# Decoder layer with gated slot attention, cross attention and routed experts

A Trainium2 kernel in raw Bass, and a series of changes to it. Each change is traced through the code, then its result is given.

The kernel sends 32 chunks of 128 tokens through gated attention, cross attention and a top-two router, then runs eight experts over groups of 256 stored rows. In `over_chunks` each engine but the sync engine has its own `step` list, in which `run(lag, work)` applies a stage to the chunk that lies `lag` steps back. Matrix results go to eight PSUM banks; a row of `turns` lists the users of one bank in order, and `bank_left` makes the tensor engine wait until the earlier users have been read. Between engines, counting semaphores order everything: a stage for chunk n usually waits for a count of n + 1. During chunk 0 the context products borrow the banks `values`, `p_cols`, `x_cols` and `read`, and the Vector engine copies them to `v_all`, raising `v_made` twice per batch.

## The inputs

The reference program's inputs, by name, type and shape:

~~~text
x: float32 [8, 512, 256]
ctx_1024: float32 [8, 64, 256]
itok_BxS_8_8191: int32 [8, 512]
itok_BxS2_1_8191: int32 [8, 64]
mask_BxSxS2_if1: int32 [8, 512, 64]
L0_attn_Wq: float32 [256, 256]
L0_attn_Wk: float32 [256, 256]
L0_attn_Wv: float32 [256, 256]
L0_attn_Wf: float32 [256, 256]
L0_attn_g_norm_w: float32 [64]
L0_attn_Wo: float32 [256, 256]
L0_xattn_W_q: float32 [256, 256]
L0_xattn_W_k: float32 [256, 256]
L0_xattn_W_v: float32 [256, 256]
L0_xattn_W_o: float32 [256, 256]
L0_ffn_Wr: float32 [256, 8]
L0_ffn_W1: float32 [8, 256, 1024]
L0_ffn_W3: float32 [8, 256, 1024]
L0_ffn_W2: float32 [8, 1024, 256]
~~~

## The kernel

This version passes the check below. Parts that the changes do not touch are left out, as marked.

~~~python
from contextlib import ExitStack
import concourse.bass as bass
import numpy as np
from concourse import mybir
ALU = mybir.AluOpType
ACT = mybir.ActivationFunctionType
AX = mybir.AxisListType
F32 = mybir.dt.float32
I32 = mybir.dt.int32
U32 = mybir.dt.uint32
F32R = mybir.dt.float32r
BF16 = mybir.dt.bfloat16
P = 128
B, T, D = 8, 512, 256
NCH = B * T // P
CPB = T // P
KT = D // P
H, M = 4, 64
PAIRS1 = H // 2
GATE_NORM = 8.0
EPS = 1e-5
XH, XD, KL = 16, 16, 64
HPT = P // XD
PAIRS = XH // 2
VW = 2 * XD + 2
XSCALE = 1.0 / 4.0
HIDDEN = 1.0e38
E, F, TOPK = 8, 1024, 2
CAP = -(-B * T * TOPK * 5 // (4 * E))
SLOTS = E * CAP
GS = 256
GPE = CAP // GS
NG = E * GPE
GPL = 2 * GPE
FT = F // P
CLAMP = 10000.0
X2_LAG = 3
LAGS = 4
PARTS = 3
ONES_AT = KL
PLACES_AT = KL + PARTS
BIAS_ROWS = KL + PARTS + PARTS * PARTS
ROW = D + 2
SPARE = B * T
ROUTE_STEPS = 11
PIECES = 6
SLOPE = [float(v) for v in np.float32(2.0 ** (-8.0 / XH)) ** np.arange(1, XH + 1, dtype=np.float32)]
SKIPPED = float(4 * SLOTS)
def decoder_layer(nc, x, qpos, kpos, mask, ctx_t, wq, wk, wv, wf, gnorm, wo,
                  xwq_t, xwk_t, xwv_t, xwo_t, wr, w1, w3, w2, out):
    key_dram = nc.dram_tensor("key_biases", (3, B * XH, KL), BF16, kind="Internal").ap()
    query_dram = nc.dram_tensor("query_places", (NCH, PARTS * PARTS, P), BF16, kind="Internal").ap()
    xe_dram = nc.dram_tensor("expert_rows", (SLOTS, ROW), F32, kind="Internal").ap()
    ctx = ExitStack()
    with ctx:
        def sb(name, shape, dt=F32):
            return ctx.enter_context(nc.sbuf_tensor(name, shape, dt))
        def sem(name):
            return ctx.enter_context(nc.semaphore(name))
# ... lines 60 to 64 left out
        def setup(name, shape, dt=F32):
            return before_experts.enter_context(nc.sbuf_tensor(name, shape, dt))
# ... lines 67 to 80 left out
        def part1(name, shape, dt=F32):
            return tiles1.enter_context(nc.sbuf_tensor(name, shape, dt))
# ... lines 83 to 164 left out
        about = sb("about", [P, 2, 2, 2])
        token = [[sb(f"token{i}{a}", [P, 1], U32) for a in range(2)] for i in range(2)]
        xe_t = [sb(f"xe_t_{part}", [P, 2, KT, GS], F32R) for part in ("hi", "lo")]
        h_a, h_f = sb("h_a", [P, 2, GS]), sb("h_f", [P, 2, GS])
        h_t = [sb(f"h_t_{part}", [P, 2, FT, GS], F32R) for part in ("hi", "lo")]
        y_s = sb("y_s", [P, 2, 2, D])
        banks = ctx.enter_context(nc.psum_tensor("banks", [P, 8 * 512], F32))
        bank = [banks[:, i * 512:(i + 1) * 512] for i in range(8)]
        turns = [
            [("counts", 4), ("e_cols0", 2), ("read", 0)],
            [("xo_cols", 3), ("qk", 0), ("scores0", 0), ("mix0", 0)],
            [("f_cols", 0), ("decay_cols", 0), ("scores1", 0), ("mix1", 0)],
            [("vf", 0), ("ks_cols", 0), ("logits", 0), ("r_cols", 3)],
            [("o_cols", 1), ("values", 2), ("sums", 0)],
            [("x_scores0", 2), ("p_cols", 0)],
            [("x_scores1", 2), ("gates", 0), ("y", 1), ("e_cols1", 2), ("xq", 1)],
            [("r_logits", 4), ("xy", 3), ("x_cols", 1)],
        ]
        tile = {t: bank[i][:, :] for i, turn in enumerate(turns) for t, _ in turn}
        KEYS_AT = ("x_cols", "read")
        VALUES_AT = ("values", "p_cols", "x_cols", "read")
        x_scores_all = banks[:, 5 * 512:7 * 512].rearrange("p (h k) -> p h k", h=XH)
        two_banks = banks[:, 512:3 * 512].rearrange("p (i c) -> p i c", i=2)[:, :, 0:D].rearrange("p i (m t) -> p i m t", m=2)
        consts_made, w_landed, ctx_landed, zeros_sent = sem("consts_made"), sem("w_landed"), sem("ctx_landed"), sem("zeros_sent")
        vf_landed, qk_landed, chunk_consts = sem("vf_landed"), sem("qk_landed"), sem("chunk_consts")
        consts_step = sem("consts_step")
# ... lines 191 to 197 left out
        def sems(names):
            return [sem(t) for t in names.split()]
# ... lines 200 to 220 left out
        left = dict(f_cols=f_cols_ok, qk=qk_ok, vf=g_ok, gates=gates_ok, decay_cols=h_ok, ks_cols=ks_ok, sums=z_ok,
                    scores0=a_ok, scores1=a_ok, logits=lg_ok, p_cols=p_ok, mix0=mix_ok, mix1=mix_ok, read=bo_ok, o_cols=o_ok, y=x1_ok,
                    x_cols=query_rows_ok, xq=xq_ok, x_scores0=sc_ok, x_scores1=sc_ok, e_cols0=et_ok, e_cols1=et_ok,
                    values=xo_ok, xo_cols=xot_ok, xy=x2_ok, r_cols=r_cols_ok, r_logits=rlg_ok, counts=taken_ok)
        sent = [sem(f"sent{i}") for i in range(4)]
        raw_landed = [sem(f"raw_landed{m}") for m in range(3)]
        w_hi_ok, w_lo_ok, xe_hi_ok, h_hi_ok, h_lo_ok = sems("w_hi_ok w_lo_ok xe_hi_ok h_hi_ok h_lo_ok")
        xe_landed = [sem(f"xe_landed{i}") for i in range(2)]
        xet_mm, xet_ok, up_mm, silu_ok, gated_ok, dn_mm, y_ok = sems("xet_mm xet_ok up_mm silu_ok gated_ok dn_mm y_ok")
        about_ok, added, held = sem("about_ok"), sem("added"), sem("held")
        x2_stored = [sem(f"x2_stored{i}") for i in range(2)]
        spare_stored = sem("spare_stored")
        def over_chunks(step, behind=None):
            def at(b, c):
                def run(lag, work):
                    n = b * CPB + c - lag
                    if 0 <= n < NCH:
                        work(n, (c - lag) % CPB, b + (c - lag) // CPB)
                return run
            for s in range(NCH):
                step(at(s // CPB, s % CPB))
            for c in range(LAGS):
                step(at(B, c))
                if behind is not None:
                    behind(c)
        def bank_left(pe, name, n):
            turn = next(t for t in turns if name in [x for x, _ in t])
            i = [x for x, _ in turn].index(name)
            lag = turn[i][1]
            for j, (other, other_lag) in enumerate(turn):
                m = n + lag - other_lag - (1 if j >= i else 0)
                if isinstance(n, int):
                    m = min(m, NCH - 1)
                    if m >= 0:
                        pe.wait_ge(left[other], m + 1)
                elif j == (i - 1) % len(turn):
                    pe.wait_ge(left[other], m + 1)
        def over_groups(eng, step):
            for j in range(GPL):
                step(0, j)
# ... lines 261 to 270 left out
        def later(n, k):
            return not isinstance(n, int) or n >= k
        def is_last(n, last):
            return isinstance(n, int) and n == last
        CONSTS = 11 + XH
        W_LOADS = 7 + B
        CHUNK_CONSTS = 9
# ... lines 278 to 281 left out
        def _(sp):
            def feat(w):
                return w.rearrange("(k p) n -> p k n", p=P)
            def load_x(n, c):
                sp.dma_start(xin[:, c, :], x_rows[bass.ds(n * P, P), :]).then_inc(x_landed[c], 16)
# ... lines 287 to 302 left out
            def empty_rows(j):
                if j == 0:
                    sp.wait_ge(consts_made, 3)
                    sp.dma_start(out[SPARE:SPARE + P, :], empty[:, 0:D]).then_inc(spare_stored, 16)
                rows = xe_dram[j * SLOTS // 4:(j + 1) * SLOTS // 4, :].rearrange("(r p) d -> p r d", p=P)
                sp.dma_start(rows, empty[:, :].rearrange("p (r d) -> p r d", r=1).to_broadcast([P, SLOTS // P // 4, ROW]))\
                  .then_inc(zeros_sent, 16)
            def load_expert(e):
                for m, (w, tiles) in enumerate(((w1, KT), (w3, KT), (w2, FT))):
                    sp.dma_start(raw[m][:, :, :].rearrange("p i n -> p (i n)").rearrange("p (k n) -> p k n", k=tiles),
                                 w[bass.ds(e, 1), :, :].rearrange("a (k p) n -> p (a k) n", p=P))\
                      .then_inc(raw_landed[m], 16)
# ... lines 315 to 319 left out
            def load_places(n):
                if later(n, 1):
                    sp.wait_ge(xs_mm, n)
                sp.dma_start(query_rows[PLACES_AT:BIAS_ROWS, :], query_dram[bass.ds(n, 1), :, :].rearrange("a r t -> (a r) t"))\
                  .then_inc(places_landed, 16)
            def key_biases():
                sp.wait_ge(consts_step, CONSTS)
                for j in range(PARTS):
                    sp.wait_ge(sl_step, 3 * j + 3)
                    rows = slice(PLACES_AT + j * PARTS, PLACES_AT + (j + 1) * PARTS)
                    sp.dma_start(key_rows[rows, :, :], sl_wide[0:PARTS, j, :, :]).then_inc(sl_landed, 16)
                sp.wait_ge(kb_step, 9)
                sp.dma_start(key_dram.rearrange("i p k -> p i k"), kb_part[:, :, :]).then_inc(parts_stored, 16)
                sp.wait_ge(qp_step, 7)
                for j in range(PARTS):
                    sp.dma_start(query_dram[:, j * PARTS:(j + 1) * PARTS, :], qp_part[0:NCH, :, :]).then_inc(parts_stored, 16)
                sp.wait_ge(parts_stored, 64)
                load_key_rows(0)
                load_places(0)
            def store_x2(n, par):
                sp.wait_ge(x2_ok, n + 1)
                sp.dma_start(out[bass.ds(n * P, P), :], x2[:, par, :]).then_inc(x2_stored[par], 16)
            def step(b, c, x_on=True):
                s = b * CPB + c
                if x_on:
                    nxt = (c + 1) % 4
                    if later(s, 3):
                        sp.wait_ge(x1_ok, s - 2)
                    sp.dma_start(xin[:, nxt, :], x_rows[bass.ds((s + 1) * P, P), :]).then_inc(x_landed[nxt], 16)
                if later(s, 2):
                    sp.wait_ge(hid_ok, s - 1)
                sp.dma_start(mask_i[:, c % 2, :], mask_rows[bass.ds(s * P, P), :]).then_inc(mask_landed[c % 2], 16)
                if later(s, 2):
                    load_places(s - 1)
                if c == 1 and later(b, 1):
                    load_key_rows(b)
                if later(s, X2_LAG):
                    store_x2(s - X2_LAG, (c - X2_LAG) % 2)
            for c in range(2 * CPB):
                step(c // CPB, c % CPB)
                if c == 0:
                    key_biases()
                if c < 4:
                    empty_rows(c)
            sp.wait_ge(ctx_mm, 1 + B // 2)
            sp.wait_ge(sl_landed, 16 * PARTS)
            load_expert(0)
            for s in range(2 * CPB, NCH):
                step(s // CPB, s % CPB, s < NCH - 1)
            load_places(NCH - 1)
            for n in range(NCH - X2_LAG, NCH):
                store_x2(n, n % 2)
            def load_group(g, par):
                sp.dma_start(xe[:, par, :, :], xe_dram[bass.ds(g * GS, GS), :].rearrange("(a p) d -> p a d", p=P))\
                  .then_inc(xe_landed[par], 16)
            for i in range(4):
                sp.wait_ge(sent[i], 16 * NCH // 2)
            for g in range(2):
                load_group(g, g)
            def group(d, j):
                g, par = d * GPL + j, j % 2
                if not isinstance(g, int) or g + 2 < NG:
                    sp.wait_ge(xet_mm, g + 1)
                    sp.wait_ge(about_ok, g + 1)
                    load_group(g + 2, par)
                if j % GPE == 0 and not (isinstance(d, int) and 2 * d + j // GPE == E - 1):
# ... lines 386 to 390 left out
        def _(pool):
# ... lines 392 to 395 left out
            pool.iota(token_no[:, :], [[P, NCH]], base=0, channel_multiplier=1,
                      allow_small_or_imprecise_dtypes=True).then_inc(consts_made, 1)
            def hold(i):
                return pool.tensor_tensor(idle_g[:, i:i + 1], half[:, 0:1], half[:, 0:1], ALU.add)
            def power(n, var, rstd, ready, done, used):
# ... lines 401 to 404 left out
            def f_power(n, c, b):
                power(n, f_var, f_rstd, f_vared, f_rstded, f_normed)
# ... lines 407 to 456 left out
            def x_power(n, c, b):
                power(n, x_var, x_rstd, x_vared, x_rstded, x_normed)
            def r_power(n, c, b):
                power(n, r_var, r_rstd, r_vared, r_rstded, r_normed)
            def head_power(n, c, b):
                power(n, b_ms, b_rms, ms_ok, rms_ok, bw_ok)
            def keys(n, c, b):
                if c == 0:
# ... lines 465 to 468 left out
                    for h in range(KT):
                        pool.tensor_tensor(
# ... lines 471 to 474 left out
                            ALU.mult).then_inc(kbd_ok, 1)
            def values(n, c, b):
                if c == 0:
                    if later(n, 1):
                        pool.wait_ge(av_mm, n)
                    else:
                        pool.wait_ge(v_made, 2 * B)
                    pool.tensor_copy(v_bd[:, :, :].rearrange("p j n -> p (j n)"),
                                     v_all[:, bass.ds(b, 1), :, :].rearrange("p a j n -> p (a j n)"))\
# ... lines 484 to 487 left out
                    pool.wait_ge(x_cols_mm, n)
                hold(2)
                pool.tensor_scalar(hid[:, :], mask_i[:, c % 2, :], 0.0, -HIDDEN, ALU.is_equal, ALU.mult)\
                    .then_inc(hid_ok, 1)
            def send_rows(n, c, b):
                par = c % 2
                if not later(n, 1):
                    pool.wait_ge(zeros_sent, 64)
                pool.wait_ge(slots_ok, n + 1)
                hold(0)
                for k in range(2):
                    pool.indirect_dma_start(
                        out=xe_dram, out_offset=bass.IndirectOffsetOnAxis(ap=send[:, par, k:k + 1], axis=0),
                        in_=r_xn[:, par, k, :], in_offset=None, bounds_check=SLOTS - 1, oob_is_err=False)\
                        .then_inc(sent[2 * par + k], 16)
            def f_power_later(n, c, b):
                if later(n, 1):
                    f_power(n, c, b)
            def step(run):
                run(0, f_power_later)
                run(2, values)
                run(1, head_power)
                run(4, send_rows)
                run(1, keys)
                run(3, r_power)
                run(1, hidden_keys)
                run(1, x_power)
            over_chunks(step)
            for i in range(2):
                pool.wait_ge(x2_stored[i], 16 * NCH // 2)
            pool.wait_ge(spare_stored, 16)
            def add_rows(g, par):
                pool.wait_ge(y_ok, g + 1)
                for a in range(2):
                    if a or later(g, 1):
                        pool.wait_ge(added, g * 32 + a * 16)
                        pool.wait_ge(held, g * 2 + a)
                    hold(1).then_inc(held, 1)
                    pool.indirect_dma_start(
                        out=out, out_offset=bass.IndirectOffsetOnAxis(ap=token[par][a][:, :], axis=0),
                        in_=y_s[:, par, a, :], in_offset=None, compute_op=ALU.add).then_inc(added, 16)
            def group(d, j):
                add_rows(d * GPL + j, j % 2)
            over_groups(pool, group)
            pool.wait_ge(added, NG * 32)
        @block.scalar
        def _(act):
# ... lines 535 to 541 left out
            def two(t):
                return t.rearrange("p (k t) -> p k t", k=2)
            def f_columns(n, c, b):
                evacuate(n, f_xnt[:, :, :], two(tile["f_cols"][:, 0:D]), f_cols_mm, qk_mm, f_cols_ok)
            def x_columns(n, c, b):
                evacuate(n, x_xnt[:, :, :], two(tile["x_cols"][:, 0:D]), x_cols_mm, xq_mm, x_cols_ok)
                if later(n, 1):
                    act.wait_ge(xs_mm, n)
                else:
                    act.wait_ge(consts_step, CONSTS)
                act.activation(query_rows[0:KL, :], tile["x_cols"][0:KL, D:D + P], ACT.Copy).then_inc(query_rows_ok, 1)
            def r_columns(n, c, b):
                evacuate(n, r_xnt[:, :, :], two(tile["r_cols"][:, 0:D]), r_cols_mm, rlg_mm, r_cols_ok)
            def x_queries(n, c, b):
                evacuate(n, xq_t[:, :, :], two(tile["xq"][:, 0:D]), xq_mm, xs_mm, xq_ok, XSCALE)
            def o_columns(n, c, b):
                evacuate(n, o_t[:, :, :], two(tile["o_cols"][:, 0:D]), o_mm, y_mm, o_ok)
            def xo_columns(n, c, b):
                evacuate(n, xo_t[:, :, :], two(tile["xo_cols"][:, 0:D]), xot_mm, xy_mm, xot_ok)
# ... lines 561 to 580 left out
            def p_columns(n, c, b):
                evacuate(n, p_t[:, :, :], two(tile["p_cols"][:, 0:D]), p_mm, read_mm, p_ok)
# ... lines 583 to 603 left out
            def one_minus(n, c, b):
# ... lines 605 to 607 left out
                act.activation(one_less[:, :], g_s[:, c % 2, :], ACT.Exp, scale=1 / GATE_NORM).then_inc(less_ok, 1)
            def gates(n, c, b):
                act.wait_ge(gates_mm, n + 1)
                if later(n, 1):
# ... lines 612 to 619 left out
                act.activation(up[:, c % 2, :], grow, ACT.Exp, scale=1 / GATE_NORM).then_inc(gates_ok, 1)
            def softmax_exp(n, c, b):
                act.wait_ge(lgd_ok, n + 1)
                if later(n, 1):
                    act.wait_ge(bp_ok, n)
                    act.wait_ge(bsum_ok, n)
                act.activation(b_e[:, :, :], lg_d[:, :, :], ACT.Exp, scale=float(M) ** -0.5).then_inc(be_ok, 1)
            def squares(n, c, b):
                act.wait_ge(read_mm, n + 1)
                if later(n, 1):
# ... lines 630 to 632 left out
            def x_exp(n, c, b):
                act.wait_ge(sc_ok, n + 1)
                if later(n, 1):
                    act.wait_ge(et_mm, n)
                act.activation(ex[:, :, :], sc[:, :, :], ACT.Exp).then_inc(ex_ok, 1)
            def router_exp(n, c, b):
                act.wait_ge(gap_ok, n + 1)
                if later(n, 1):
                    act.wait_ge(slots_ok, n)
                act.activation(r_e[:, :], gap[:, :], ACT.Exp).then_inc(re_ok, 1)
            def step(run):
                run(0, f_columns)
                run(3, xo_columns)
                run(0, f_absolute)
                run(4, router_exp)
                run(0, qk_sigmoid)
                run(0, one_minus)
                run(0, gates)
                run(1, o_columns)
                run(2, x_exp)
                run(0, ks_columns)
                run(0, context_keys)
                run(2, e_columns)
                run(1, x_columns)
                run(0, softmax_exp)
                run(3, r_columns)
                run(0, p_columns)
                run(1, x_queries)
                run(0, squares)
            def split_weights(e, par, piece):
                m, i = piece // 2, piece % 2
                act.wait_ge(raw_landed[m], e * 16 + 16)
                act.activation(w_s[par][m][0][:, i, :], raw[m][:, i, :], ACT.Copy).then_inc(w_hi_ok, 1)
            def behind(c):
                if c < 3:
                    for piece in (2 * c, 2 * c + 1):
                        split_weights(0, 0, piece)
            over_chunks(step, behind)
            def columns(g, par):
                act.wait_ge(xet_mm, g + 1)
                if later(g, 2):
                    act.wait_ge(up_mm, (g - 1) * FT)
                act.activation(xe_t[0][:, par, :, :].rearrange("p k t -> p (k t)"), bank[0][:, :], ACT.Copy)\
                   .then_inc(xe_hi_ok, 1)
            def hidden_high(g, par, f):
                act.wait_ge(gated_ok, g * FT + f + 1)
                if f == 0 and later(g, 2):
# ... lines 680 to 702 left out
        def _(dve):
            dve.memset(tile["sums"], 0.0)
            for t in (*hk, *hv):
                dve.memset(t[:, :, :], 0.0).then_inc(halves_zeroed, 1)
            def hold():
                dve.memset(idle_v[:, :], 0.0)
            def statistics(n, src, st, mv, var, step_s, vared_s, rstded_s):
# ... lines 710 to 717 left out
            def norm(n, src, dst, mv, rstd, rstded_s, normed_s):
                dve.wait_ge(rstded_s, n + 1)
                dve.tensor_scalar(dst, src, mv[:, 0:1], rstd[:, 0:1], ALU.subtract, ALU.mult).then_inc(normed_s, 1)
            def wide(t, n):
                return t.rearrange("p (h a) -> p h a", a=1).to_broadcast([P, t.shape[1], n])
            def heads(t):
                return t.rearrange("p (h m) -> p h m", h=H)
            def two(t):
                return t.rearrange("p (k t) -> p k t", k=2)
# ... lines 727 to 734 left out
            def context_values(part):
                for b in range(part * B // 4, (part + 1) * B // 4):
                    dve.wait_ge(ctx_mm, 2 + b // 2)
                    dve.tensor_tensor(
                        v_all[:, b, :, 0:2 * XD].rearrange("p j (i d) -> p j i d", i=2),
                        tile[VALUES_AT[b // 2]][:, b % 2 * D:(b % 2 + 1) * D].rearrange("p (j i d) -> p j i d", j=PAIRS, i=2),
                        pair_of[:, :].rearrange("p (a i b) -> p a i b", a=1, b=1).to_broadcast([P, PAIRS, 2, XD]),
                        ALU.mult).then_inc(v_made, 1)
                    dve.tensor_copy(v_all[:, b, :, 2 * XD:VW],
                                    pair_of[:, :].rearrange("p (a i) -> p a i", a=1).to_broadcast([P, PAIRS, 2]))\
                       .then_inc(v_made, 1)
            def small_tables():
                dve.wait_ge(w_landed, W_LOADS * 16)
                for k in range(KT):
                    dve.tensor_scalar(wo_s[:, k, :], wo_raw[:, k, :], gn[:, 0:1], None, ALU.mult).then_inc(small_made, 1)
                dve.tensor_copy(qp[:, :], qp_i[:, :]).then_inc(qp_step, 1)
                dve.tensor_reduce(slope[:, :], slope_of[:, :, :].rearrange("p b h -> p (b h)"), AX.X, ALU.add).then_inc(kb_step, 1)
                dve.tensor_copy(kp[:, :], kp_i[:, :]).then_inc(kb_step, 1)
                dve.wait_ge(kb_step, 2)
                dve.tensor_reduce(kp_top[:, :], kp[:, :], AX.X, ALU.max).then_inc(kb_step, 1)
                dve.wait_ge(kb_step, 3)
                hold()
                dve.tensor_scalar(kb[:, 0, :], kp[:, :], kp_top[:, 0:1], slope[:, 0:1], ALU.subtract, ALU.mult).then_inc(kb_step, 1)
                for i in range(PARTS):
                    dve.wait_ge(kb_step, 4 + 2 * i)
                    dve.tensor_copy(kb_part[:, i, :], kb[:, i, :]).then_inc(kb_step, 1)
                    if i < 2:
                        dve.wait_ge(kb_step, 5 + 2 * i)
                        dve.tensor_tensor(kb[:, i + 1, :], kb[:, i, :], kb_part[:, i, :], ALU.subtract).then_inc(kb_step, 1)
                dve.wait_ge(qp_mm, 1)
                dve.tensor_copy(qp_row[0:NCH, 0, :], tile["xy"][0:NCH, 0:P]).then_inc(qp_step, 1)
                for i in range(PARTS):
                    dve.wait_ge(qp_step, 2 + 2 * i)
                    dve.tensor_copy(qp_part[0:NCH, i, :], qp_row[0:NCH, i, :]).then_inc(qp_step, 1)
                    if i < 2:
                        dve.wait_ge(qp_step, 3 + 2 * i)
                        dve.tensor_tensor(qp_row[0:NCH, i + 1, :], qp_row[0:NCH, i, :], qp_part[0:NCH, i, :], ALU.subtract)\
                           .then_inc(qp_step, 1)
            def f_statistics(n, c, b):
                dve.wait_ge(x_landed[c], (n - c) * 4 + 16)
                statistics(n, xin[:, c, :], f_st, f_mv, f_var, f_stats, f_vared, f_rstded)
# ... lines 776 to 825 left out
            def causal_scores(n, c, b):
                if later(n, 1):
                    dve.wait_ge(logits_mm, n)
                dve.wait_ge(scores_mm, n + 1)
                dve.tensor_tensor(a_s[:, :, :].rearrange("p (m i) t -> p i m t", i=2), two_banks, causal_h, ALU.mult)\
                   .then_inc(a_ok, 1)
# ... lines 832 to 847 left out
            def softmax_sum(n, c, b):
                dve.wait_ge(be_ok, n + 1)
                dve.tensor_reduce(b_sum[:, :], b_e[:, :, :], AX.X, ALU.add).then_inc(bsum_ok, 1)
                dve.wait_ge(bsum_ok, n + 1)
                dve.reciprocal(b_rec[:, :], b_sum[:, :]).then_inc(brec_ok, 1)
            def causal_mix(n, c, b):
                if later(n, 1):
                    dve.wait_ge(read_mm, n)
                dve.wait_ge(mix_mm, n + 1)
                dve.tensor_tensor(bt_s[:, :, :].rearrange("p (m i) t -> p i m t", i=2), two_banks, causal_h, ALU.mult)\
                   .then_inc(mix_ok, 1)
# ... lines 859 to 871 left out
            def head_weights(n, c, b):
                dve.wait_ge(rms_ok, n + 1)
                dve.tensor_tensor(b_w[:, :], b_rms[:, :], b_rec[:, :], ALU.mult).then_inc(bw_ok, 1)
# ... lines 875 to 957 left out
            def places(n, c, b):
                dve.wait_ge(cnt_mm, n + 1)
                if later(n, 1):
                    dve.wait_ge(taken_ok, n)
                dve.tensor_tensor(place[:, :], tile["counts"][:, 0:E], taken[:, :], ALU.add).then_inc(place_ok, 1)
                dve.wait_ge(place_ok, n + 1)
                dve.tensor_tensor(taken[:, :], tile["counts"][:, E:2 * E], taken[:, :], ALU.add).then_inc(taken_ok, 1)
                dve.tensor_tensor(place_h[:, :, :], hot[:, :, :],
                                  place[:, :].rearrange("p (a e) -> p a e", a=1).to_broadcast([P, 2, E]),
                                  ALU.mult).then_inc(route_step, 1)
                dve.tensor_scalar(base[:, :], top_f[:, :], float(CAP), None, ALU.mult).then_inc(route_step, 1)
                dve.wait_ge(re_ok, n + 1)
                dve.tensor_scalar(r_den[:, :], r_e[:, :], 1.0, 1e-12, ALU.add, ALU.add).then_inc(route_step, 1)
# ... lines 971 to 983 left out
            def f_norm_and_context(n, c, b):
                f_norm(n, c, b)
                if not later(n, 1):
                    double_context()
            def states_and_values(n, c, b):
                if not later(n, 1):
                    context_values(0)
                start_states(n, c, b)
            def sum_and_values(n, c, b):
                softmax_sum(n, c, b)
                if not later(n, 1):
                    for part in (2, 3):
                        context_values(part)
            def scores_and_context(n, c, b):
                causal_scores(n, c, b)
                if not later(n, 1):
                    context_values(1)
            def mix_and_tables(n, c, b):
                causal_mix(n, c, b)
                if not later(n, 1):
                    small_tables()
            def step(run):
                run(0, f_statistics)
                run(0, f_norm_and_context)
                run(1, end_states)
                run(1, head_squares)
                run(1, head_squares2)
                run(2, x_maximum)
                run(1, head_weights)
                run(1, head_outputs)
                run(2, x_less)
                run(4, top_two)
                run(0, log_gates)
                run(4, places)
                run(0, queries_keys)
                run(0, slot_values)
                run(3, residual2)
                run(0, states_and_values)
                run(3, r_statistics)
                run(1, residual1)
                run(1, x_statistics)
                run(0, scores_and_context)
                run(1, x_norm)
                run(3, r_norm)
                run(0, slot_logits)
                run(0, gate_probs)
                run(0, sum_and_values)
                run(2, x_denominators)
                run(2, x_outputs)
                run(0, mix_and_tables)
            def split_weights(e, par, piece):
                m, i = piece // 2, piece % 2
                dve.wait_ge(w_hi_ok, e * PIECES + piece + 1)
                hi, lo = w_s[par][m]
                dve.tensor_tensor(lo[:, i, :], raw[m][:, i, :], hi[:, i, :], ALU.subtract).then_inc(w_lo_ok, 1)
            def behind(c):
                if c < 3:
                    for piece in (2 * c, 2 * c + 1):
                        split_weights(0, 0, piece)
            over_chunks(step, behind)
            def columns(g, par):
                dve.wait_ge(xe_hi_ok, g + 1)
                if later(g, 2):
                    dve.wait_ge(up_mm, (g - 1) * FT)
                hi, lo = (t[:, par, :, :].rearrange("p k t -> p (k t)") for t in xe_t)
                dve.tensor_tensor(lo, bank[0][:, :], hi, ALU.subtract).then_inc(xet_ok, 1)
            def gated(g, par, f):
                n = g * FT + f
                dve.wait_ge(silu_ok, n + 1)
# ... lines 1053 to 1062 left out
            def results(g, par):
                dve.wait_ge(dn_mm, g + 1)
                if later(g, 2):
                    dve.wait_ge(added, (g - 1) * 32)
                dve.wait_ge(about_ok, g + 1)
                for a in range(2):
                    dve.tensor_copy(token[par][a][:, :], about[:, par, a, 0:1])
# ... lines 1070 to 1073 left out
            def read_about(g, par):
                if later(g, 2):
                    dve.wait_ge(y_ok, g - 1)
                dve.wait_ge(xe_landed[par], (g - par) * 8 + 16)
                dve.tensor_copy(about[:, par, :, :], xe[:, par, :, D:ROW]).then_inc(about_ok, 1)
            columns(0, 0)
            for g in range(2):
# ... lines 1081 to 1100 left out
        def _(pe):
            def flip(dst, tiles, done):
                for i, t in enumerate(tiles):
                    last = pe.transpose(dst[0:t.shape[1], i * P:(i + 1) * P], t, ident[:, :])
                last.then_inc(done, 1)
# ... lines 1106 to 1109 left out
            def halves(t):
                return [t[:, k * P:(k + 1) * P] for k in range(2)]
# ... lines 1112 to 1118 left out
            def context_values(part):
                for b in range(part * B // 4, (part + 1) * B // 4):
                    last = product(tile[VALUES_AT[b // 2]][:, b % 2 * D:(b % 2 + 1) * D], [
                        (ctx2[:, k, b, :, :].rearrange("p a k -> p (a k)"), xw[:, 2, k, :]) for k in range(KT)])
                last.then_inc(ctx_mm, 1)
            def query_positions():
                pe.wait_ge(w_landed, W_LOADS * 16)
                pe.wait_ge(qp_step, 1)
                pe.wait_ge(v_made, 2 * B)
                pe.transpose(tile["xy"][0:NCH, 0:P], qp[:, :], ident[:, :]).then_inc(qp_mm, 1)
            pe.wait_ge(chunk_consts, CHUNK_CONSTS)
            def f_columns(n, c, b):
                pe.wait_ge(f_normed, n + 1)
                bank_left(pe, "f_cols", n)
                flip(tile["f_cols"], halves(f_xn), f_cols_mm)
            def project_vf(n, c, b):
# ... lines 1135 to 1137 left out
                bank_left(pe, "vf", n)
                product(tile["vf"], [(f_xnt[:, k, :], w_in[:, k, 2 * D:4 * D]) for k in range(KT)]).then_inc(vf_mm, 1)
            def project_qk(n, c, b):
                if not later(n, 1):
# ... lines 1142 to 1146 left out
                product(tile["qk"][:, D:2 * D], [(f_xnt[:, k, :], w_in[:, k, D:2 * D]) for k in range(KT)])\
                    .then_inc(qk_mm, 1)
            def sum_gates(n, c, b):
                pe.wait_ge(g_ok, n + 1)
                bank_left(pe, "gates", n)
                product(tile["gates"][:, 0:D], [(tri_half[:, :], g_s[:, c % 2, :])])
                now_last = [c % 2] if c == 0 else [c % 2, 1 - c % 2]
                product(tile["gates"][:, D:2 * D], [(half[:, :], g_s[:, i, :]) for i in now_last]).then_inc(gates_mm, 1)
            def decay_columns(n, c, b):
                pe.wait_ge(decay_ok, n + 1)
                bank_left(pe, "decay_cols", n)
                flip(tile["decay_cols"], halves(decay), decay_mm)
            def ks_columns(n, c, b):
                pe.wait_ge(s_ok, n + 1)
                pe.wait_ge(qk_ok, n + 1)
                bank_left(pe, "ks_cols", n)
                flip(tile["ks_cols"], halves(k_s[:, c % 2, :]) + halves(s_s[:, c % 2, :]), ks_mm)
            def sum_states(n, c, b):
                pe.wait_ge(v_ok, n + 1)
                if not later(n, 1):
                    pe.wait_ge(v_made, 2 * B // 4)
                bank_left(pe, "sums", n)
                for a, (keys, rows) in enumerate(((k_s, s_s), (s_s, v_s))):
                    for h in range(H):
                        i, cols = h % 2, slice(h * M, (h + 1) * M)
                        last = product(tile["sums"][M * i:M * i + M, a * D + h * M:a * D + (h + 1) * M],
                                       [(keys[:, c % 2, cols], rows[:, c % 2, cols])])
                last.then_inc(sums_mm, 1)
            def by_pair(names, keys, queries):
                for m in range(PAIRS1):
# ... lines 1177 to 1180 left out
            def scores(n, c, b):
                pe.wait_ge(kt_ok, n + 1)
                for name in ("scores0", "scores1"):
                    bank_left(pe, name, n)
                by_pair(("scores0", "scores1"), k_t, q_t[:, c % 2, :, :]).then_inc(scores_mm, 1)
            def with_states(dst, queries, states, weights, rows, weights_ok, n):
                for m in range(PAIRS1):
# ... lines 1188 to 1192 left out
                        last = pe.matmul(dst[:, cols], weights[:, h, :], rows[:, cols], start=False, stop=(h % 2 == 1))
                return last
            def logits(n, c, b):
                pe.wait_ge(h_ok, n + 1)
                bank_left(pe, "logits", n)
                last = with_states(tile["logits"], q_t[:, c % 2, :, :], hk[c % 2], a_s, s_s[:, c % 2, :], a_ok, n)
                last.then_inc(logits_mm, 1)
            def p_columns(n, c, b):
                pe.wait_ge(bp_ok, n + 1)
                if not later(n, 1):
                    pe.wait_ge(v_made, 2 * B // 2)
                bank_left(pe, "p_cols", n)
                flip(tile["p_cols"], halves(b_p), p_mm)
            def mix(n, c, b):
                pe.wait_ge(p_ok, n + 1)
                for name in ("mix0", "mix1"):
                    bank_left(pe, name, n)
                by_pair(("mix0", "mix1"), s_t, p_t).then_inc(mix_mm, 1)
            def read_out(n, c, b):
                pe.wait_ge(p_ok, n + 1)
                bank_left(pe, "read", n)
                last = with_states(tile["read"], p_t, hv[c % 2], bt_s, v_s[:, c % 2, :], mix_ok, n)
                last.then_inc(read_mm, 1)
            def o_columns(n, c, b):
                pe.wait_ge(bo_ok, n + 1)
                bank_left(pe, "o_cols", n)
                flip(tile["o_cols"], halves(b_o[:, :, :].rearrange("p h m -> p (h m)")), o_mm)
            def project_o(n, c, b):
                pe.wait_ge(o_ok, n + 1)
                if not later(n, 1):
                    pe.wait_ge(small_made, 2)
                bank_left(pe, "y", n)
                product(tile["y"][:, 0:D], [(o_t[:, k, :], wo_s[:, k, :]) for k in range(2)]).then_inc(y_mm, 1)
            def x_columns(n, c, b):
                pe.wait_ge(x_normed, n + 1)
                pe.wait_ge(hid_ok, n + 1)
# ... lines 1229 to 1231 left out
                flip(tile["x_cols"], halves(x_xn) + [hid[:, :]], x_cols_mm)
            def x_queries(n, c, b):
                pe.wait_ge(x_cols_ok, n + 1)
                bank_left(pe, "xq", n)
# ... lines 1236 to 1274 left out
            def xo_columns(n, c, b):
                pe.wait_ge(xo_ok, n + 1)
                bank_left(pe, "xo_cols", n)
                flip(tile["xo_cols"], halves(x_o[:, :, :].rearrange("p j n -> p (j n)")), xot_mm)
            def x_project_o(n, c, b):
                pe.wait_ge(xot_ok, n + 1)
                bank_left(pe, "xy", n)
                product(tile["xy"][:, 0:D], [(xo_t[:, k, :], xw[:, 3, k, :]) for k in range(KT)]).then_inc(xy_mm, 1)
            def r_columns(n, c, b):
                pe.wait_ge(r_normed, n + 1)
                bank_left(pe, "r_cols", n)
                flip(tile["r_cols"], halves(r_xn[:, c % 2, 0, :]), r_cols_mm)
            def r_logits(n, c, b):
                pe.wait_ge(r_cols_ok, n + 1)
                bank_left(pe, "r_logits", n)
                product(tile["r_logits"][:, 0:E], [(r_xnt[:, k, :], wr_s[:, k, :]) for k in range(KT)]).then_inc(rlg_mm, 1)
            def counts(n, c, b):
                pe.wait_ge(both_ok, n + 1)
                bank_left(pe, "counts", n)
                product(tile["counts"][:, 0:E], [(before[:, :], both[:, :])])
                product(tile["counts"][:, E:2 * E], [(all_b[:, :], both[:, :])]).then_inc(cnt_mm, 1)
            def project_qk_and_context(n, c, b):
                project_qk(n, c, b)
                if not later(n, 1):
                    context_keys()
                    context_values(0)
            def scores_and_values(n, c, b):
                scores(n, c, b)
                if not later(n, 1):
                    context_values(1)
            def logits_and_values(n, c, b):
                logits(n, c, b)
                if not later(n, 1):
                    pe.wait_ge(k_made, 1)
                    context_values(2)
                    context_values(3)
            def read_and_positions(n, c, b):
                if not later(n, 1):
                    pe.wait_ge(v_made, 2 * B)
                read_out(n, c, b)
                if not later(n, 1):
                    query_positions()
            def step(run):
                run(2, x_scores)
                run(0, f_columns)
                run(4, r_logits)
                run(3, xo_columns)
                run(0, project_vf)
                run(0, project_qk_and_context)
                run(1, o_columns)
                run(4, counts)
                run(0, sum_gates)
                run(3, x_project_o)
                run(0, decay_columns)
                run(0, ks_columns)
                run(1, project_o)
                run(0, scores_and_values)
                run(2, e_columns)
                run(0, logits_and_values)
                run(1, x_columns)
                run(2, values)
                run(3, r_columns)
                run(0, p_columns)
                run(1, x_queries)
                run(0, mix)
                run(0, sum_states)
                run(0, read_and_positions)
            over_chunks(step)
            def columns(g, par):
                pe.wait_ge(xe_landed[par], (g - par) * 8 + 16)
                if later(g, 1):
                    pe.wait_ge(xet_ok, g)
                flip(bank[0], [xe[:, par, a, k * P:(k + 1) * P] for k in range(KT) for a in range(2)], xet_mm)
            def split_product(dst, pairs):
                return product(dst, [(lhs[i], rhs[k]) for lhs, rhs in pairs for i, k in ((0, 0), (0, 1), (1, 0))])
            def hidden(g, j):
                par, w = j % 2, w_s[j // GPE]
# ... lines 1352 to 1386 left out
def kernel(x, ctx_1024, itok_BxS_8_8191, itok_BxS2_1_8191, mask_BxSxS2_if1, L0_attn_Wq, L0_attn_Wk, L0_attn_Wv,
# ... lines 1388 to 1400 left out
    for name, a in laid_out.items():
        a = np.ascontiguousarray(a)
        arrays[f"in_{name}"] = a
        args.append(nc.dram_tensor(f"in_{name}", a.shape, mybir.dt.from_np(a.dtype), kind="ExternalInput").ap())
    args.append(nc.dram_tensor("out_dram", (B * T + P, D), F32, kind="ExternalOutput").ap())
# ... lines 1406 to 1408 left out
~~~

## The check

Each version is built for the chip and then run in the instruction-level simulator with its race detector on. The run must end, and the outputs must be finite and agree with the reference within bounds. A version can fail by a data race (a PSUM bank conflict among them), a semaphore race, a deadlock, NaN or inf, wrong values, a read of memory that it has not written, or a refusal by the build. The simulator fills memory that was never written with NaN and refuses most reads of bytes that still belong to an earlier tile.

## Change 1, to the kernel above

~~~diff
--- before.py
+++ after.py
@@ -35,7 +35,7 @@
 FT = F // P
 CLAMP = 10000.0
 X2_LAG = 3
-LAGS = 4
+LAGS = 5
 PARTS = 3
 ONES_AT = KL
 PLACES_AT = KL + PARTS
@@ -171,14 +171,14 @@
         banks = ctx.enter_context(nc.psum_tensor("banks", [P, 8 * 512], F32))
         bank = [banks[:, i * 512:(i + 1) * 512] for i in range(8)]
         turns = [
-            [("counts", 4), ("e_cols0", 2), ("read", 0)],
-            [("xo_cols", 3), ("qk", 0), ("scores0", 0), ("mix0", 0)],
-            [("f_cols", 0), ("decay_cols", 0), ("scores1", 0), ("mix1", 0)],
-            [("vf", 0), ("ks_cols", 0), ("logits", 0), ("r_cols", 3)],
-            [("o_cols", 1), ("values", 2), ("sums", 0)],
-            [("x_scores0", 2), ("p_cols", 0)],
-            [("x_scores1", 2), ("gates", 0), ("y", 1), ("e_cols1", 2), ("xq", 1)],
-            [("r_logits", 4), ("xy", 3), ("x_cols", 1)],
+            [("counts", 5), ("e_cols0", 3), ("read", 1)],
+            [("scores0", 1), ("mix0", 1), ("xo_cols", 3), ("qk", 0)],
+            [("decay_cols", 1), ("scores1", 1), ("mix1", 1), ("f_cols", 0)],
+            [("ks_cols", 1), ("logits", 1), ("r_cols", 4), ("vf", 0)],
+            [("o_cols", 2), ("values", 3), ("sums", 1)],
+            [("p_cols", 1), ("x_scores0", 2)],
+            [("gates", 1), ("y", 2), ("e_cols1", 3), ("xq", 2), ("x_scores1", 2)],
+            [("xy", 4), ("x_cols", 2), ("r_logits", 4)],
         ]
         tile = {t: bank[i][:, :] for i, turn in enumerate(turns) for t, _ in turn}
         KEYS_AT = ("x_cols", "read")
@@ -227,7 +227,7 @@
         w_hi_ok, w_lo_ok, xe_hi_ok, h_hi_ok, h_lo_ok = sems("w_hi_ok w_lo_ok xe_hi_ok h_hi_ok h_lo_ok")
         xe_landed = [sem(f"xe_landed{i}") for i in range(2)]
         xet_mm, xet_ok, up_mm, silu_ok, gated_ok, dn_mm, y_ok = sems("xet_mm xet_ok up_mm silu_ok gated_ok dn_mm y_ok")
-        about_ok, added, held = sem("about_ok"), sem("added"), sem("held")
+        about_ok, added, held, held_send = sem("about_ok"), sem("added"), sem("held"), sem("held_send")
         x2_stored = [sem(f"x2_stored{i}") for i in range(2)]
         spare_stored = sem("spare_stored")
         def over_chunks(step, behind=None):
@@ -494,7 +494,9 @@
                 if not later(n, 1):
                     pool.wait_ge(zeros_sent, 64)
                 pool.wait_ge(slots_ok, n + 1)
-                hold(0)
+                if later(n, 1):
+                    pool.wait_ge(held_send, n)
+                hold(0).then_inc(held_send, 1)
                 for k in range(2):
                     pool.indirect_dma_start(
                         out=xe_dram, out_offset=bass.IndirectOffsetOnAxis(ap=send[:, par, k:k + 1], axis=0),
@@ -505,11 +507,11 @@
                     f_power(n, c, b)
             def step(run):
                 run(0, f_power_later)
-                run(2, values)
+                run(5, send_rows)
                 run(1, head_power)
-                run(4, send_rows)
                 run(1, keys)
                 run(3, r_power)
+                run(2, values)
                 run(1, hidden_keys)
                 run(1, x_power)
             over_chunks(step)
@@ -641,10 +643,16 @@
                     act.wait_ge(slots_ok, n)
                 act.activation(r_e[:, :], gap[:, :], ACT.Exp).then_inc(re_ok, 1)
             def step(run):
+                run(1, softmax_exp)
+                run(2, x_columns)
+                run(1, p_columns)
+                run(4, r_columns)
+                run(2, x_queries)
+                run(4, router_exp)
+                run(1, squares)
                 run(0, f_columns)
                 run(3, xo_columns)
                 run(0, f_absolute)
-                run(4, router_exp)
                 run(0, qk_sigmoid)
                 run(0, one_minus)
                 run(0, gates)
@@ -653,12 +661,6 @@
                 run(0, ks_columns)
                 run(0, context_keys)
                 run(2, e_columns)
-                run(1, x_columns)
-                run(0, softmax_exp)
-                run(3, r_columns)
-                run(0, p_columns)
-                run(1, x_queries)
-                run(0, squares)
             def split_weights(e, par, piece):
                 m, i = piece // 2, piece % 2
                 act.wait_ge(raw_landed[m], e * 16 + 16)
@@ -1003,16 +1005,21 @@
                 if not later(n, 1):
                     small_tables()
             def step(run):
+                run(1, gate_probs)
                 run(0, f_statistics)
+                run(3, x_denominators)
+                run(1, sum_and_values)
+                run(3, x_outputs)
                 run(0, f_norm_and_context)
-                run(1, end_states)
+                run(1, mix_and_tables)
+                run(4, top_two)
                 run(1, head_squares)
                 run(1, head_squares2)
+                run(1, end_states)
+                run(1, head_weights)
                 run(2, x_maximum)
-                run(1, head_weights)
                 run(1, head_outputs)
                 run(2, x_less)
-                run(4, top_two)
                 run(0, log_gates)
                 run(4, places)
                 run(0, queries_keys)
~~~

The change sets `LAGS` to 5, rewrites the lags and order in `turns`, adds `held_send` around `hold(0)`, and reorders the Pool, Scalar and Vector `step` lists, leaving the tensor engine's list alone. Two things are to be checked: whether the lags and order in `turns` match the tensor engine's `step`, and whether the Vector `step` runs `gate_probs`, `sum_and_values` and `x_outputs` exactly once per chunk.

`bank_left` computes `m = n + lag - other_lag - (1 if j >= i else 0)`, so only lag differences and list order count. Each new row of `turns` is the old row with all lags raised by one, or a rotation in which the entries sent to the end keep their lags while the others gain one. For `p_cols` against `x_scores0` the old row gives n + 0 - 2 = n - 2 and the new row n + 1 - 2 - 1 = n - 2. The tensor engine's unchanged `step` therefore waits for the same chunks.

The Vector `step` gains `run(1, sum_and_values)` near its head and keeps `run(0, sum_and_values)` near its end; `gate_probs`, `x_denominators`, `x_outputs` and `mix_and_tables` are doubled too.

Step 0 calls `softmax_sum` with n = 0 and brings `bsum_ok` to 1. Step 1 calls it with n = 0 again. The reduction rewrites `b_sum`, and `dve.wait_ge(bsum_ok, n + 1)` asks for 1, already there. `dve.reciprocal` then reads `b_sum` unordered against that write. The Trainium skill's page "VectorE: DVE Perf Modes" says consecutive Vector instructions are no fence for such a read.

Verdict: it fails with a data race.

Result: the version failed with a data race.

~~~text
RaceCondition: Single-core race (core 0)
READ(b_sum) without proper synchronization with prior op WRITE(b_sum) which is DVE instruction #67, but this READ is only synchronized with DVE instructions through #65.
Prior Instruction I-5965 : DVE TensorReduce wait:S[be_ok]>=1 out=[dt.float32@b_sum_set:[[4, 128], [1, 4]]] in=[dt.float32@b_e_set:[[256, 128], [64, 4], [1, 64]]] op=AluOpType.add axis=AxisListType.X  update:S[bsum_ok]++1
Current Instruction I-5967 : DVE Reciprocal wait:S[bsum_ok]>=1 out=[dt.float32@b_rec_set:[[4, 128], [1, 4]]] in=[dt.float32@b_sum_set:[[4, 128], [1, 4]]]  update:S[brec_ok]++1
~~~

## Change 2, to the kernel above

~~~diff
--- before.py
+++ after.py
@@ -230,15 +230,18 @@
         about_ok, added, held = sem("about_ok"), sem("added"), sem("held")
         x2_stored = [sem(f"x2_stored{i}") for i in range(2)]
         spare_stored = sem("spare_stored")
-        def over_chunks(step, behind=None):
+        def over_chunks(eng, step, behind=None):
             def at(b, c):
                 def run(lag, work):
                     n = b * CPB + c - lag
-                    if 0 <= n < NCH:
+                    if not isinstance(n, int) or 0 <= n < NCH:
                         work(n, (c - lag) % CPB, b + (c - lag) // CPB)
                 return run
-            for s in range(NCH):
-                step(at(s // CPB, s % CPB))
+            for c in range(2 * CPB):
+                step(at(c // CPB, c % CPB))
+            with eng.Fori(2, B) as b:
+                for c in range(CPB):
+                    step(at(b, c))
             for c in range(LAGS):
                 step(at(B, c))
                 if behind is not None:
@@ -361,11 +364,14 @@
                     key_biases()
                 if c < 4:
                     empty_rows(c)
-            sp.wait_ge(ctx_mm, 1 + B // 2)
+            sp.wait_ge(ctx_mm, 1 + B)
             sp.wait_ge(sl_landed, 16 * PARTS)
             load_expert(0)
-            for s in range(2 * CPB, NCH):
-                step(s // CPB, s % CPB, s < NCH - 1)
+            with sp.Fori(2, B - 1) as b:
+                for c in range(CPB):
+                    step(b, c)
+            for c in range(CPB):
+                step(B - 1, c, c < CPB - 1)
             load_places(NCH - 1)
             for n in range(NCH - X2_LAG, NCH):
                 store_x2(n, n % 2)
@@ -512,7 +518,7 @@
                 run(3, r_power)
                 run(1, hidden_keys)
                 run(1, x_power)
-            over_chunks(step)
+            over_chunks(pool, step)
             for i in range(2):
                 pool.wait_ge(x2_stored[i], 16 * NCH // 2)
             pool.wait_ge(spare_stored, 16)
@@ -667,7 +673,7 @@
                 if c < 3:
                     for piece in (2 * c, 2 * c + 1):
                         split_weights(0, 0, piece)
-            over_chunks(step, behind)
+            over_chunks(act, step, behind)
             def columns(g, par):
                 act.wait_ge(xet_mm, g + 1)
                 if later(g, 2):
@@ -992,12 +998,8 @@
             def sum_and_values(n, c, b):
                 softmax_sum(n, c, b)
                 if not later(n, 1):
-                    for part in (2, 3):
+                    for part in (1, 2, 3):
                         context_values(part)
-            def scores_and_context(n, c, b):
-                causal_scores(n, c, b)
-                if not later(n, 1):
-                    context_values(1)
             def mix_and_tables(n, c, b):
                 causal_mix(n, c, b)
                 if not later(n, 1):
@@ -1022,7 +1024,7 @@
                 run(3, r_statistics)
                 run(1, residual1)
                 run(1, x_statistics)
-                run(0, scores_and_context)
+                run(0, causal_scores)
                 run(1, x_norm)
                 run(3, r_norm)
                 run(0, slot_logits)
@@ -1040,7 +1042,7 @@
                 if c < 3:
                     for piece in (2 * c, 2 * c + 1):
                         split_weights(0, 0, piece)
-            over_chunks(step, behind)
+            over_chunks(dve, step, behind)
             def columns(g, par):
                 dve.wait_ge(xe_hi_ok, g + 1)
                 if later(g, 2):
@@ -1163,8 +1165,6 @@
                 flip(tile["ks_cols"], halves(k_s[:, c % 2, :]) + halves(s_s[:, c % 2, :]), ks_mm)
             def sum_states(n, c, b):
                 pe.wait_ge(v_ok, n + 1)
-                if not later(n, 1):
-                    pe.wait_ge(v_made, 2 * B // 4)
                 bank_left(pe, "sums", n)
                 for a, (keys, rows) in enumerate(((k_s, s_s), (s_s, v_s))):
                     for h in range(H):
@@ -1199,8 +1199,6 @@
                 last.then_inc(logits_mm, 1)
             def p_columns(n, c, b):
                 pe.wait_ge(bp_ok, n + 1)
-                if not later(n, 1):
-                    pe.wait_ge(v_made, 2 * B // 2)
                 bank_left(pe, "p_cols", n)
                 flip(tile["p_cols"], halves(b_p), p_mm)
             def mix(n, c, b):
@@ -1339,7 +1337,7 @@
                 run(0, mix)
                 run(0, sum_states)
                 run(0, read_and_positions)
-            over_chunks(step)
+            over_chunks(pe, step)
             def columns(g, par):
                 pe.wait_ge(xe_landed[par], (g - par) * 8 + 16)
                 if later(g, 1):
~~~

The change rolls the middle chunks into `Fori` loops, moves `context_values(1)` into `sum_and_values`, drops two `v_made` waits, and makes the sync engine wait for `1 + B` on `ctx_mm`. Two things are to be checked: whether `ctx_mm` reaches `1 + B`, and whether the context values in the `p_cols` bank are read before `p_columns` writes that bank.

With B = 8 each tensor-engine `context_values(part)` covers two batches and ends in one `last.then_inc(ctx_mm, 1)`. The Vector engine counts these four increments as 2 to 5 through `dve.wait_ge(ctx_mm, 2 + b // 2)`, and they occur in chunk 0 only. `sp.wait_ge(ctx_mm, 1 + B)` asks for 9, which never comes. That halts the sync engine, but only after the eight steps of its first loop; chunk 0 breaks before.

`VALUES_AT[1]` is `p_cols`, bank 5, with the products of batches 2 and 3. The Vector engine now reads them in `sum_and_values`, behind `softmax_sum`. On the tensor engine `p_columns` for n = 0 waits for `bp_ok`; its `bank_left` adds no wait, since m is -2 for `x_scores0` and -1 for `p_cols`, and no `v_made` wait stands ahead of it.

`bp_ok` cannot follow those reads. `sum_and_values` does not raise it, and the next Vector work, `causal_mix`, needs `mix_mm`, hence these very transposes. So the transposes write bank 5 with nothing ordering them against the Vector read: the products can be overwritten, and the two engines can collide in the bank.

Verdict: it fails with a data race.

Result: the version failed with a data race.

~~~text
PsumBankConflict: PSUM bank conflict (core 0): DVE READ(banks) and the earlier PE WRITE(banks) both use PSUM bank 5, partitions 0-31, and nothing orders them: the earlier instruction is PE instruction #50 and engine DVE is only synchronized with PE instructions through #40. Two engines may not access one 2048-byte PSUM bank within the same 32-partition quadrant at the same time, reads included and whether or not their bytes overlap (here partitions 0-127 on PE and 0-127 on DVE): the bank is one single-ported RAM per partition and the hardware does not arbitrate. On trn2 the NEFF runs to completion and NRT reports TRAINIUM_NC_ERROR_TYPE_PSUM_COLLISION (NRT_EXEC_COMPLETED_WITH_ERR, code 1004), a colliding read can return corrupted data and a colliding Activation or DVE write is mostly dropped; measured for every pairing of a PE write, an Activation read or write and a DVE read or write in one block, clean across quadrants and across banks. Order the two with a semaphore wait, or put them on different banks. (neuron-cc's scheduler fences such pairs, in a pass concourse does not run; Tile serializes the accesses to each PSUM bank.)
[cut]
~~~

## Change 3, to the kernel above

~~~diff
--- before.py
+++ after.py
@@ -35,7 +35,7 @@
 FT = F // P
 CLAMP = 10000.0
 X2_LAG = 3
-LAGS = 4
+LAGS = 5
 PARTS = 3
 ONES_AT = KL
 PLACES_AT = KL + PARTS
@@ -227,7 +227,7 @@
         w_hi_ok, w_lo_ok, xe_hi_ok, h_hi_ok, h_lo_ok = sems("w_hi_ok w_lo_ok xe_hi_ok h_hi_ok h_lo_ok")
         xe_landed = [sem(f"xe_landed{i}") for i in range(2)]
         xet_mm, xet_ok, up_mm, silu_ok, gated_ok, dn_mm, y_ok = sems("xet_mm xet_ok up_mm silu_ok gated_ok dn_mm y_ok")
-        about_ok, added, held = sem("about_ok"), sem("added"), sem("held")
+        about_ok, added, held, held_send = sem("about_ok"), sem("added"), sem("held"), sem("held_send")
         x2_stored = [sem(f"x2_stored{i}") for i in range(2)]
         spare_stored = sem("spare_stored")
         def over_chunks(step, behind=None):
@@ -494,7 +494,9 @@
                 if not later(n, 1):
                     pool.wait_ge(zeros_sent, 64)
                 pool.wait_ge(slots_ok, n + 1)
-                hold(0)
+                if later(n, 1):
+                    pool.wait_ge(held_send, n)
+                hold(0).then_inc(held_send, 1)
                 for k in range(2):
                     pool.indirect_dma_start(
                         out=xe_dram, out_offset=bass.IndirectOffsetOnAxis(ap=send[:, par, k:k + 1], axis=0),
@@ -505,11 +507,11 @@
                     f_power(n, c, b)
             def step(run):
                 run(0, f_power_later)
-                run(2, values)
+                run(5, send_rows)
                 run(1, head_power)
-                run(4, send_rows)
                 run(1, keys)
                 run(3, r_power)
+                run(2, values)
                 run(1, hidden_keys)
                 run(1, x_power)
             over_chunks(step)
@@ -641,10 +643,16 @@
                     act.wait_ge(slots_ok, n)
                 act.activation(r_e[:, :], gap[:, :], ACT.Exp).then_inc(re_ok, 1)
             def step(run):
+                run(1, softmax_exp)
+                run(2, x_columns)
+                run(1, p_columns)
+                run(4, r_columns)
+                run(2, x_queries)
+                run(4, router_exp)
+                run(1, squares)
                 run(0, f_columns)
                 run(3, xo_columns)
                 run(0, f_absolute)
-                run(4, router_exp)
                 run(0, qk_sigmoid)
                 run(0, one_minus)
                 run(0, gates)
@@ -1003,16 +1011,21 @@
                 if not later(n, 1):
                     small_tables()
             def step(run):
+                run(1, gate_probs)
                 run(0, f_statistics)
+                run(3, x_denominators)
+                run(1, sum_and_values)
+                run(3, x_outputs)
                 run(0, f_norm_and_context)
-                run(1, end_states)
+                run(1, mix_and_tables)
+                run(4, top_two)
                 run(1, head_squares)
                 run(1, head_squares2)
+                run(1, end_states)
+                run(1, head_weights)
                 run(2, x_maximum)
-                run(1, head_weights)
                 run(1, head_outputs)
                 run(2, x_less)
-                run(4, top_two)
                 run(0, log_gates)
                 run(4, places)
                 run(0, queries_keys)
@@ -1021,16 +1034,11 @@
                 run(0, states_and_values)
                 run(3, r_statistics)
                 run(1, residual1)
+                run(0, scores_and_context)
                 run(1, x_statistics)
-                run(0, scores_and_context)
-                run(1, x_norm)
                 run(3, r_norm)
                 run(0, slot_logits)
-                run(0, gate_probs)
-                run(0, sum_and_values)
-                run(2, x_denominators)
-                run(2, x_outputs)
-                run(0, mix_and_tables)
+                run(1, x_norm)
             def split_weights(e, par, piece):
                 m, i = piece // 2, piece % 2
                 dve.wait_ge(w_hi_ok, e * PIECES + piece + 1)
@@ -1315,30 +1323,30 @@
                 if not later(n, 1):
                     query_positions()
             def step(run):
+                run(5, counts)
+                run(2, o_columns)
+                run(1, sum_gates)
+                run(4, x_project_o)
+                run(1, decay_columns)
+                run(1, ks_columns)
+                run(2, project_o)
+                run(1, scores_and_values)
+                run(3, e_columns)
+                run(1, logits_and_values)
+                run(3, values)
+                run(2, x_columns)
+                run(4, r_columns)
+                run(1, p_columns)
+                run(2, x_queries)
+                run(1, mix)
+                run(4, r_logits)
+                run(1, sum_states)
+                run(1, read_and_positions)
+                run(3, xo_columns)
+                run(0, f_columns)
                 run(2, x_scores)
-                run(0, f_columns)
-                run(4, r_logits)
-                run(3, xo_columns)
                 run(0, project_vf)
                 run(0, project_qk_and_context)
-                run(1, o_columns)
-                run(4, counts)
-                run(0, sum_gates)
-                run(3, x_project_o)
-                run(0, decay_columns)
-                run(0, ks_columns)
-                run(1, project_o)
-                run(0, scores_and_values)
-                run(2, e_columns)
-                run(0, logits_and_values)
-                run(1, x_columns)
-                run(2, values)
-                run(3, r_columns)
-                run(0, p_columns)
-                run(1, x_queries)
-                run(0, mix)
-                run(0, sum_states)
-                run(0, read_and_positions)
             over_chunks(step)
             def columns(g, par):
                 pe.wait_ge(xe_landed[par], (g - par) * 8 + 16)
~~~

The change sets `LAGS` to 5, adds `held_send` around `hold(0)`, and reorders and relags the `step` lists of the Pool, Scalar, Vector and tensor engines, with `turns` as before. Two things are to be checked: whether the Scalar `step` runs `softmax_exp`, `x_columns` and `p_columns` exactly once per chunk, and whether the lags in `turns` match the tensor engine's new `step`.

The Scalar `step` gains `run(1, softmax_exp)`, `run(2, x_columns)`, `run(1, p_columns)`, `run(4, r_columns)`, `run(2, x_queries)` and `run(1, squares)` at its head. Its end still has `run(1, x_columns)`, `run(0, softmax_exp)`, `run(3, r_columns)`, `run(0, p_columns)`, `run(1, x_queries)` and `run(0, squares)`. All six run twice per chunk.

In `turns`, `bank_left` uses lag differences and order only. For `r_logits`, m is n + 4 - 3 - 1 = n against `xy` and n + 2 against `x_cols`. The new tensor `step` runs `x_project_o` at lag 4 and `x_columns` at lag 2 ahead of `r_logits` at lag 4, which are those chunks. The old rows fit.

Step 0 ends with `squares` for n = 0. Step 1 repeats `softmax_exp` and `p_columns` for n = 0; their first runs are behind the `read_mm` that Scalar has awaited, since `read_out` follows `p_ok`. Then `squares` for n = 0 repeats: `act.wait_ge(read_mm, n + 1)` asks for the same 1, and nothing waits for the first `squares` before its output is rewritten. The doubled counts also let chunk 1's waits, such as `p_ok` at 2, pass on chunk 0.

Verdict: it fails with a data race.

Result: the version failed with a data race.

~~~text
RaceCondition: Single-core race (core 0)
WRITE(b_sq) without proper synchronization with prior op WRITE(b_sq) which is Activation instruction #19, but this WRITE is only synchronized with Activation instructions through #18.
Prior Instruction I-2023 : ACT Activation wait:S[read_mm]>=1 out=[dt.float32@b_sq_set:[[256, 128], [1, 256]]] in=[dt.float32@banks_set:[[4096, 128], [1, 256]], 0, 1, 0] func=ActivationFunctionType.Square  update:S[sq_ok]++1
Current Instruction I-2029 : ACT Activation wait:S[read_mm]>=1 out=[dt.float32@b_sq_set:[[256, 128], [1, 256]]] in=[dt.float32@banks_set:[[4096, 128], [1, 256]], 0, 1, 0] func=ActivationFunctionType.Square  update:S[sq_ok]++1
~~~

## Change 4, to the kernel above

~~~diff
--- before.py
+++ after.py
@@ -230,15 +230,18 @@
         about_ok, added, held = sem("about_ok"), sem("added"), sem("held")
         x2_stored = [sem(f"x2_stored{i}") for i in range(2)]
         spare_stored = sem("spare_stored")
-        def over_chunks(step, behind=None):
+        def over_chunks(eng, step, behind=None):
             def at(b, c):
                 def run(lag, work):
                     n = b * CPB + c - lag
-                    if 0 <= n < NCH:
+                    if not isinstance(n, int) or 0 <= n < NCH:
                         work(n, (c - lag) % CPB, b + (c - lag) // CPB)
                 return run
-            for s in range(NCH):
-                step(at(s // CPB, s % CPB))
+            for c in range(2 * CPB):
+                step(at(c // CPB, c % CPB))
+            with eng.Fori(2, B) as b:
+                for c in range(CPB):
+                    step(at(b, c))
             for c in range(LAGS):
                 step(at(B, c))
                 if behind is not None:
@@ -364,8 +367,11 @@
             sp.wait_ge(ctx_mm, 1 + B // 2)
             sp.wait_ge(sl_landed, 16 * PARTS)
             load_expert(0)
-            for s in range(2 * CPB, NCH):
-                step(s // CPB, s % CPB, s < NCH - 1)
+            with sp.Fori(2, B - 1) as b:
+                for c in range(CPB):
+                    step(b, c)
+            for c in range(CPB):
+                step(B - 1, c, c < CPB - 1)
             load_places(NCH - 1)
             for n in range(NCH - X2_LAG, NCH):
                 store_x2(n, n % 2)
@@ -512,7 +518,7 @@
                 run(3, r_power)
                 run(1, hidden_keys)
                 run(1, x_power)
-            over_chunks(step)
+            over_chunks(pool, step)
             for i in range(2):
                 pool.wait_ge(x2_stored[i], 16 * NCH // 2)
             pool.wait_ge(spare_stored, 16)
@@ -667,7 +673,7 @@
                 if c < 3:
                     for piece in (2 * c, 2 * c + 1):
                         split_weights(0, 0, piece)
-            over_chunks(step, behind)
+            over_chunks(act, step, behind)
             def columns(g, par):
                 act.wait_ge(xet_mm, g + 1)
                 if later(g, 2):
@@ -1040,7 +1046,7 @@
                 if c < 3:
                     for piece in (2 * c, 2 * c + 1):
                         split_weights(0, 0, piece)
-            over_chunks(step, behind)
+            over_chunks(dve, step, behind)
             def columns(g, par):
                 dve.wait_ge(xe_hi_ok, g + 1)
                 if later(g, 2):
@@ -1199,8 +1205,6 @@
                 last.then_inc(logits_mm, 1)
             def p_columns(n, c, b):
                 pe.wait_ge(bp_ok, n + 1)
-                if not later(n, 1):
-                    pe.wait_ge(v_made, 2 * B // 2)
                 bank_left(pe, "p_cols", n)
                 flip(tile["p_cols"], halves(b_p), p_mm)
             def mix(n, c, b):
@@ -1339,7 +1343,7 @@
                 run(0, mix)
                 run(0, sum_states)
                 run(0, read_and_positions)
-            over_chunks(step)
+            over_chunks(pe, step)
             def columns(g, par):
                 pe.wait_ge(xe_landed[par], (g - par) * 8 + 16)
                 if later(g, 1):
~~~

The change rolls the middle chunks into `Fori` loops on every engine and drops the first-chunk `v_made` wait from `p_columns`. Two things are to be checked: whether `bank_left`'s single wait for a non-integer `n` covers every earlier user of the bank, and whether the wait on `bp_ok` orders `p_columns` after the Vector engine's `context_values(1)` reads of the `p_cols` bank.

For a loop value `bank_left` waits on the entry `(i - 1) % len(turn)`, the bank's preceding user. Rows follow the tensor `step`: bank 6 lists `x_scores1`, `gates`, `y`, `e_cols1`, `xq`, and `step` runs `x_scores`, `sum_gates`, `project_o`, `e_columns`, `x_queries`. In step s, `gates` waits for `sc_ok` of chunk s - 2; that `x_scores1` had itself waited for `xq_ok` of chunk n + 2 - 1 - 1 = n = s - 2. The waits sit in one stream, so each covers the users before it. Steps 0 to 7 and the tail have integers and wait for every user.

Batches 2 and 3 lie in bank 5. The Vector engine reads them in `context_values(1)`, directly behind `causal_scores`. Its `a_s` feeds `logits`, the logits feed `softmax_exp`, and that function awaits `bp_ok` before rewriting `b_e`: the semaphore marks a use of `b_e`, in `gate_probs`, listed after `scores_and_context`. The Trainium skill's page "PSUM — Partial Sum Buffer" calls the Vector queue strict FIFO. So `pe.wait_ge(bp_ok, n + 1)` places the first `p_columns` after those reads.

Verdict: it passes the check.

Result: the version passed the check.

## Change 5, on top of change 4

~~~diff
--- before.py
+++ after.py
@@ -1169,8 +1169,6 @@
                 flip(tile["ks_cols"], halves(k_s[:, c % 2, :]) + halves(s_s[:, c % 2, :]), ks_mm)
             def sum_states(n, c, b):
                 pe.wait_ge(v_ok, n + 1)
-                if not later(n, 1):
-                    pe.wait_ge(v_made, 2 * B // 4)
                 bank_left(pe, "sums", n)
                 for a, (keys, rows) in enumerate(((k_s, s_s), (s_s, v_s))):
                     for h in range(H):
@@ -1205,6 +1203,8 @@
                 last.then_inc(logits_mm, 1)
             def p_columns(n, c, b):
                 pe.wait_ge(bp_ok, n + 1)
+                if not later(n, 1):
+                    pe.wait_ge(v_made, 2 * B // 2)
                 bank_left(pe, "p_cols", n)
                 flip(tile["p_cols"], halves(b_p), p_mm)
             def mix(n, c, b):
~~~

The change removes the first-chunk `v_made` wait from `sum_states` and puts one for `2 * B // 2` into `p_columns`. Two things are to be checked: whether the context values in the bank that `values` and `sums` share are read before `sum_states` writes it, and whether `v_made` can reach `2 * B // 2` without work that waits for the first `p_columns`.

`values` and `sums` share bank 4, and `VALUES_AT[0]` puts the products of batches 0 and 1 there. The Vector engine raises `v_made` twice per batch, so 4 means that batches 0 and 1 are copied and 8 means 0 to 3. The tensor `step` runs `p_columns`, then `mix`, then `sum_states`. `p_columns` for n = 0 now waits for `2 * B // 2` = 8. By the Trainium skill's page "PSUM — Partial Sum Buffer", matmuls start and complete in program order, so those of `sum_states` come behind that wait and after every read of batches 0 and 1.

The eight increments come from `context_values(0)` in `states_and_values` and `context_values(1)` in `scores_and_context`. They need `ctx_mm` at 2 and 3, raised in `project_qk_and_context` and `scores_and_values`, and `causal_scores` needs `scores_mm`, raised in `scores`; all three stand ahead of `p_columns` in the tensor `step`.

The first Vector work that needs `p_columns` is `causal_mix`, through `mix_mm`, in the last entry of its list. `v_made` reaches 8 before that, and no circle forms.

Verdict: it passes the check.

Result: the version passed the check.

## Change 6, on top of change 5

~~~diff
--- before.py
+++ after.py
@@ -1028,7 +1028,7 @@
                 run(3, r_statistics)
                 run(1, residual1)
                 run(1, x_statistics)
-                run(0, scores_and_context)
+                run(0, causal_scores)
                 run(1, x_norm)
                 run(3, r_norm)
                 run(0, slot_logits)
@@ -1169,6 +1169,8 @@
                 flip(tile["ks_cols"], halves(k_s[:, c % 2, :]) + halves(s_s[:, c % 2, :]), ks_mm)
             def sum_states(n, c, b):
                 pe.wait_ge(v_ok, n + 1)
+                if not later(n, 1):
+                    pe.wait_ge(v_made, 2 * B // 4)
                 bank_left(pe, "sums", n)
                 for a, (keys, rows) in enumerate(((k_s, s_s), (s_s, v_s))):
                     for h in range(H):
~~~

The change runs `causal_scores` in place of `scores_and_context` in the Vector engine's `step` and restores the first-chunk `v_made` wait in `sum_states`. Two things are to be checked: whether `v_made` reaches the `2 * B // 4` that `sum_states` awaits before that function runs, and whether all four parts of `context_values` still run on the Vector engine, so that `v_made` reaches `2 * B`.

B is 8, so each Vector `context_values(part)` handles two batches and raises `v_made` by 4. Part 0 runs in `states_and_values` once `ctx_mm` is 2, which `project_qk_and_context` supplies early in the tensor `step`. The 4 that `sum_states` awaits in chunk 0 is therefore there.

Part 1 was called from `scores_and_context` alone, and the Vector `step` now runs `causal_scores` instead. Parts 2 and 3 remain in `sum_and_values`. The total is 3 × 4 = 12, and the calls stand under `if not later(n, 1):`, so no later chunk adds to it.

In chunk 0 the `p_columns` wait for 8 passes once part 2 is copied, and `mix` and `sum_states` follow. `read_and_positions` then executes `pe.wait_ge(v_made, 2 * B)`, which asks for 16 and finds 12. Neither `read_out` nor `query_positions` runs. Scalar's `squares` waits for `read_mm` at 1. The Vector engine, past `causal_mix`, waits in `small_tables` for `qp_mm` at 1, which only `query_positions` raises. Pool waits in `f_power` for chunk 1's variance, listed behind `small_tables`. The sync engine cannot pass `key_biases`, which needs `qp_step` at 7, raised behind that `qp_mm` wait. No engine can move.

Verdict: it deadlocks.

Result: the version deadlocked.

~~~text
DeadlockException: Deadlock detected!
simulate(): machine quiescent with 22 timeline(s) still parked — deadlock:
  core 0 I-1513: parked on SemWait { wait: SyncWait { sync_type: semaphore, id: 168, ant_name: Some("read_mm"), wait_mode: sem_ge_imm, wait_value: Some(1), wait_reg: None }, receive_overhead_ns: 8 }
  core 0 I-1515: parked on DeviceAcquire { device: Engine { engine: Activation, component: WAIT_STAGE }, role: OTHER, parts: DeviceParts { mask: 65535, mode: 0 } }
  core 0 I-4060: parked on SemWait { wait: SyncWait { sync_type: semaphore, id: 111, ant_name: Some("qp_mm"), wait_mode: sem_ge_imm, wait_value: Some(1), wait_reg: None }, receive_overhead_ns: 7 }
  core 0 I-4062: parked on DeviceAcquire { device: Engine { engine: DVE, component: WAIT_STAGE }, role: OTHER, parts: DeviceParts { mask: 65535, mode: 0 } }
[cut]
~~~
